# A change to a kernel

A Trainium2 kernel in raw Bass. Each change is traced through the code before it is run; then its result is given, and at the end why.

## The inputs

From the reference program:

~~~python
kernel_name = 'mk_xattn_ffn_d1_seqx_r2_228e2e'
~~~

The reference program's inputs, by name, type and shape:

~~~text
x: float32 [8, 1024, 1024]
ctx_2048: float32 [8, 64, 1024]
mask_BxS2_bk0: bool [8, 64]
L0_ffn_weight: float32 [1024, 1024]
L0_ffn_lora_A: float32 [8, 16, 1024]
L0_ffn_lora_B: float32 [8, 1024, 16]
L0_ffn_router_w: float32 [8, 1024]
~~~

## The kernel

This version passes the check below.

~~~python
import concourse.bass as bass
from concourse import mybir
from contextlib import ExitStack
def xattn_lora_moe_kernel(
    nc: bass.Bass,
    x_in: bass.AP,
    xT_in: bass.AP,
    ctx_in: bass.AP,
    mask_in: bass.AP,
    wT_in: bass.AP,
    bT_in: bass.AP,
    out: bass.AP,
):
    f32 = mybir.dt.float32
    f32r = mybir.dt.float32r
    u8 = mybir.dt.uint8
    u32 = mybir.dt.uint32
    ALU = mybir.AluOpType
    ACT = mybir.ActivationFunctionType
    AX = mybir.AxisListType
    P = 128
    NT, _, D = x_in.shape
    NB, M, _ = ctx_in.shape
    ER, O = bT_in.shape
    WC = wT_in.shape[2]
    LR = WC - O
    E = LR - ER
    R = ER // E
    C = D // P
    HC = C // 2
    H = 512
    TPB = NT // NB
    T2 = 2 * P
    XS = 4
    Q = 4
    QP = P // Q
    DQ = D // Q
    DVE_Q = 1
    ACT_Q = Q - DVE_Q
    EPS = 1e-5
    SCALING = 2.0
    SCALE = float(D) ** -0.5
    MASKED = 1e30
    assert D == 2 * H and O == 2 * H and M * 2 == P and ER == P and TPB % XS == 0
    SIDE = WC // 6 * 2
    W0 = O - 2 * SIDE
    GROUPS = [(0, W0 + LR), (W0 + LR, SIDE), (W0 + LR + SIDE, SIDE)]
    OUTS = [(0, W0), (W0, SIDE), (W0 + SIDE, SIDE)]
    G = len(GROUPS)
    WPARTS = 4
    CP = C // WPARTS
    def count(tile, per, more=0):
        b, j = tile
        return b * (TPB * per) + (j * per + more)
    def after(tile, n):
        return (tile[0], tile[1] + n)
    def exists(tile):
        return not isinstance(tile[0], int) or tile[0] * TPB + tile[1] < NT
    def slot(tile):
        return tile[1] % XS
    def pairs(tile, per, more=0):
        b, j = tile
        return b * (TPB // 2 * per) + (j // 2 * per + more)
    stack = ExitStack()
    with stack:
        def sb(name, shape, dt=f32):
            return stack.enter_context(nc.sbuf_tensor(name, shape, dt))
        def ps(name, shape):
            return stack.enter_context(nc.psum_tensor(name, shape, f32))
        def sem(name):
            return stack.enter_context(nc.semaphore(name))
        w_hi = sb("w_hi", [P, C, WC], f32r)
        w_lo = sb("w_lo", [P, C, WC], f32r)
        b_hi = sb("b_hi", [P, O], f32r)
        b_lo = sb("b_lo", [P, O], f32r)
        w_raw = [sb(f"w_raw{i}", [P, C, GROUPS[0][1]]) for i in range(2)]
        b_raw = sb("b_raw", [P, O])
        ctxT = sb("ctxT", [P, C, 2 * M], f32r)
        ctx_hi = sb("ctx_hi", [P, D], f32r)
        ctx_lo = sb("ctx_lo", [P, D], f32r)
        ctx_raw = sb("ctx_raw", [P, D])
        ctx_centred = sb("ctx_centred", [P, D])
        ctx_stats = sb("ctx_stats", [P, 12])
        ctx_mean_var = sb("ctx_mean_var", [P, 2])
        mask_raw = sb("mask_raw", [P, M], u8)
        mask_f = sb("mask_f", [P, M])
        mask_bias = sb("mask_bias", [P, M])
        any_valid = sb("any_valid", [P, 1])
        x = sb("x", [P, XS, D])
        xn2 = sb("xn2", [P, Q, D // Q])
        xT_raw = sb("xT_raw", [P, 2, C, T2])
        xT_hi = sb("xT_hi", [P, C, T2], f32r)
        xT_lo = sb("xT_lo", [P, C, T2], f32r)
        sT = sb("sT", [P, T2])
        x2T = sb("x2T", [P, C, P])
        xT2_hi = sb("xT2_hi", [P, 2, C, P], f32r)
        xT2_lo = sb("xT2_lo", [P, 2, C, P], f32r)
        ident = sb("ident", [P, P])
        iota8 = sb("iota8", [P, E])
        neg_half = sb("neg_half", [P, 1])
        stats1 = sb("stats1", [P, 12])
        mean_var1 = sb("mean_var1", [P, 2])
        var_eps1 = sb("var_eps1", [P, 1])
        rstd1 = sb("rstd1", [P, 1])
        stats2 = sb("stats2", [P, 12])
        mean_var2 = sb("mean_var2", [P, 2])
        var_eps2 = sb("var_eps2", [P, 1])
        rstd2 = sb("rstd2", [P, 1])
        neg_mean2 = sb("neg_mean2", [P, 1])
        shift2 = sb("shift2", [P, 1])
        s_part = sb("s_part", [P, M])
        s_all = sb("s_all", [P, M])
        neg_max = sb("neg_max", [P, 1])
        e_all = sb("e_all", [P, M])
        e_split = sb("e_split", [P, 2 * M], f32r)
        e_sum = sb("e_sum", [P, 1])
        e_inv = sb("e_inv", [P, 1])
        e_scale = sb("e_scale", [P, 1])
        eT = sb("eT", [P, P], f32r)
        top8 = sb("top8", [P, 8])
        top8_at = sb("top8_at", [P, 8], u32)
        top2_at = sb("top2_at", [P, 2])
        gate_num = sb("gate_num", [P, 2])
        gate_den = sb("gate_den", [P, 1])
        gate_inv = sb("gate_inv", [P, 1])
        gate = sb("gate", [P, 2])
        gate_a = sb("gate_a", [P, E])
        gate_b = sb("gate_b", [P, E])
        w_dense = sb("w_dense", [P, E])
        h = sb("h", [P, ER])
        hT_hi = sb("hT_hi", [P, P], f32r)
        hT_lo = sb("hT_lo", [P, P], f32r)
        base_ps = [[ps(f"base_ps{g}_{k}", [P, H]) for k in range(2 if g == 0 else 1)] for g in range(G)]
        s_ps = ps("s_ps", [P, H])
        h_ps = ps("h_ps", [P, H])
        ro_ps = ps("ro_ps", [P, D])
        st_ps = ro_ps[:, 0:2 * M]
        et_ps = ro_ps[:, H:H + P]
        def base_bank(tile, g):
            return base_ps[g][tile[1] % len(base_ps[g])]
        def lr_ps(tile):
            return base_bank(tile, 0)[:, W0:W0 + LR]
        def half(t, i):
            return t[:, i * H:(i + 1) * H]
        def chunks(t, i):
            return t[:, i * HC:(i + 1) * HC, :].rearrange("p c n -> p (c n)")
        def both_rows(t, i):
            return half(t, i).rearrange("p (c k m) -> p c k m", c=HC, k=2)[:, :, 0, :]
        def c_half(t, i):
            return t[:, i * HC:(i + 1) * HC, :]
        def w_columns(t, g):
            c0, n = GROUPS[g]
            return t[:, :, c0:c0 + n]
        def w_part(t, g, r):
            return w_columns(t, g)[:, r * CP:(r + 1) * CP, :]
        def raw_part(g, r):
            return w_raw[g % 2][:, r * CP:(r + 1) * CP, 0:GROUPS[g][1]]
        x_loaded = [sem(f"x_loaded{s}") for s in range(XS)]
        stored = [sem(f"stored{s}") for s in range(XS)]
        xT_loaded = [sem(f"xT_loaded{i}") for i in range(2)]
        ctx_loaded = [sem(f"ctx_loaded{i}") for i in range(3)]
        w_loaded = [sem(f"w_loaded{g}") for g in range(G)]
        b_loaded = sem("b_loaded")
        constants_ready = sem("constants_ready")
        ident_zeroed = sem("ident_zeroed")
        waits_alone = sem("waits_alone")
        w_hi_done = [sem(f"w_hi_done{g}") for g in range(G)]
        w_split = [sem(f"w_split{g}") for g in range(G)]
        b_hi_done = sem("b_hi_done")
        b_split = sem("b_split")
        ctx_step = sem("ctx_step")
        ctxT_done = sem("ctxT_done")
        ctxT_hi_done = sem("ctxT_hi_done")
        ctxT_split = sem("ctxT_split")
        ctx_hi_done = sem("ctx_hi_done")
        ctx_split = sem("ctx_split")
        mask_step = sem("mask_step")
        ln1_step = sem("ln1_step")
        rstd1_done = sem("rstd1_done")
        xT_hi_done = sem("xT_hi_done")
        xT_split = sem("xT_split")
        sT_done = sem("sT_done")
        sT_copied = sem("sT_copied")
        scores_done = sem("scores_done")
        softmax_step = sem("softmax_step")
        exp_done = sem("exp_done")
        e_split_done = sem("e_split_done")
        eT_done = sem("eT_done")
        eT_copied = sem("eT_copied")
        readout_done = sem("readout_done")
        x1_done = sem("x1_done")
        ln2_step = sem("ln2_step")
        rstd2_done = sem("rstd2_done")
        neg_mean2_done = sem("neg_mean2_done")
        shift2_done = sem("shift2_done")
        xn2_act_done = sem("xn2_act_done")
        xn2_dve_done = sem("xn2_dve_done")
        x2T_done = sem("x2T_done")
        x2T_hi_done = sem("x2T_hi_done")
        x2T_split = sem("x2T_split")
        lr_done = sem("lr_done")
        router_step = sem("router_step")
        gate_exp_done = sem("gate_exp_done")
        h_done = sem("h_done")
        hT_done = sem("hT_done")
        hT_hi_done = sem("hT_hi_done")
        hT_split = sem("hT_split")
        base_done = sem("base_done")
        FREE = 2 * G
        out_done = sem("out_done")
        block = stack.enter_context(nc.Block())
        def w_low(engine, g, r):
            engine.wait_ge(w_hi_done[g], r + 1)
            engine.tensor_tensor(w_part(w_lo, g, r), raw_part(g, r), w_part(w_hi, g, r).bitcast(f32),
                                 ALU.subtract).then_inc(w_split[g], 1)
        @block.sync
        def _(sp):
            def load_x(tile):
                b, j = tile
                sp.dma_start(x[:, slot(tile), :], x_in[b * TPB + j]).then_inc(x_loaded[slot(tile)], 16)
            def load_xT(tile):
                b, j = tile
                k = j // 2 % 2
                sp.dma_start(xT_raw[:, k], xT_in[b * (TPB // 2) + j // 2]).then_inc(xT_loaded[k], 16)
            def load_ctx(b):
                sp.dma_start(ctx_raw[0:M, :], ctx_in[b]).then_inc(ctx_loaded[0], 16)
                sp.dma_start(ctx_raw[M:P, :], ctx_in[b]).then_inc(ctx_loaded[1], 16)
                sp.dma_start(mask_raw[:, :], mask_in[b].partition_broadcast(P)).then_inc(ctx_loaded[2], 16)
            def load_w(g):
                c0, n = GROUPS[g]
                sp.dma_start(w_raw[g % 2][:, :, 0:n], wT_in[:, :, c0:c0 + n]).then_inc(w_loaded[g], 16)
            load_ctx(0)
            load_xT((0, 0))
            load_x((0, 0))
            load_w(0)
            load_w(1)
            load_x((0, 1))
            load_xT((0, 2))
            sp.wait_ge(w_split[0], WPARTS)
            load_w(2)
            load_x((0, 2))
            sp.dma_start(b_raw[:, :], bT_in).then_inc(b_loaded, 16)
            load_x((0, 3))
            def step(tile):
                b, j = tile
                if j % 2 == 0 and exists(after(tile, 4)):
                    sp.wait_ge(xT_split, pairs(tile, 2, 2))
                    load_xT(after(tile, 4))
                sp.wait_ge(out_done, count(tile, G, FREE + G))
                sp.dma_start(out[b * TPB + j], x[:, slot(tile), :]).then_inc(stored[slot(tile)], 16)
                if exists(after(tile, XS)):
                    sp.wait_ge(stored[slot(tile)], b * (16 * TPB // XS) + 16 * (j // XS + 1))
                    load_x(after(tile, XS))
                if j == 0 and exists((b, TPB)):
                    sp.wait_ge(ctx_split, b + 1)
                    sp.wait_ge(mask_step, b * 3 + 3)
                    load_ctx(b + 1)
            with sp.Fori(0, NB - 1) as b:
                for j in range(TPB):
                    step((b, j))
            for j in range(TPB):
                step((NB - 1, j))
            for s in range(XS):
                sp.wait_ge(stored[s], 16 * NT // XS)
        @block.gpsimd
        def _(pool):
            pool.memset(ident[:, :], 0.0).then_inc(ident_zeroed, 1)
            pool.wait_ge(ident_zeroed, 1)
            pool.affine_select(out=ident[:, :], in_=ident[:, :], compare_op=ALU.not_equal, fill=1.0,
                               base=0, pattern=[[-1, P]], channel_multiplier=1).then_inc(constants_ready, 1)
            for e in range(E):
                pool.memset(iota8[:, e:e + 1], float(e)).then_inc(constants_ready, 1)
            pool.memset(gate_num[:, 0:1], 1.0).then_inc(constants_ready, 1)
            pool.memset(neg_half[:, :], -0.5).then_inc(constants_ready, 1)
            pool.wait_ge(constants_ready, E + 3)
            def rstd(tile, var_eps, out_, steps, done):
                pool.wait_ge(steps, count(tile, 4, 4))
                pool.tensor_tensor(out_[:, :], var_eps[:, :], neg_half[:, :], ALU.pow).then_inc(done, 1)
            def norm1(tile):
                rstd(tile, var_eps1, rstd1, ln1_step, rstd1_done)
            def norm2(tile):
                rstd(tile, var_eps2, rstd2, ln2_step, rstd2_done)
                pool.wait_ge(neg_mean2_done, count(tile, 1, 1))
                pool.wait_ge(rstd2_done, count(tile, 1, 1))
                pool.tensor_tensor(shift2[:, :], neg_mean2[:, :], rstd2[:, :], ALU.mult).then_inc(shift2_done, 1)
            def xT_low(tile, i):
                pool.wait_ge(xT_hi_done, pairs(tile, 2, i + 1))
                pool.tensor_tensor(c_half(xT_lo, i), c_half(xT_raw[:, tile[1] // 2 % 2], i),
                                   c_half(xT_hi, i).bitcast(f32), ALU.subtract).then_inc(xT_split, 1)
            def step(tile):
                if tile[1] % 2 == 1 and exists(after(tile, 3)):
                    for i in range(2):
                        xT_low(after(tile, 3), i)
                if exists(after(tile, 2)):
                    norm1(after(tile, 2))
                    norm2(after(tile, 2))
            norm1((0, 0))
            norm1((0, 1))
            norm2((0, 0))
            norm2((0, 1))
            for i in range(2):
                xT_low((0, 2), i)
            for r in range(WPARTS):
                w_low(pool, G - 1, r)
            with pool.Fori(0, NB - 1) as b:
                for j in range(TPB):
                    step((b, j))
            for j in range(TPB):
                step((NB - 1, j))
        @block.scalar
        def _(act):
            def ctxT_high(b):
                for i in range(2):
                    act.wait_ge(ctxT_done, b * 2 + i + 1)
                    act.copy(ctxT[:, i * HC:(i + 1) * HC, 0:M], both_rows(ro_ps, i)).then_inc(ctxT_hi_done, 1)
            def ctx_high(b):
                act.wait_ge(ctx_loaded[0], b * 16 + 16)
                act.wait_ge(ctx_loaded[1], b * 16 + 16)
                act.wait_ge(readout_done, count((b, 0), 2))
                act.copy(ctx_hi[:, :], ctx_raw[:, :]).then_inc(ctx_hi_done, 1)
            def xT_high(tile, i):
                b, j = tile
                k = j // 2 % 2
                act.wait_ge(xT_loaded[k], b * (16 * TPB // 4) + 16 * (j // 4 + 1))
                act.wait_ge(sT_done, pairs(tile, 1))
                act.copy(c_half(xT_hi, i), c_half(xT_raw[:, k], i)).then_inc(xT_hi_done, 1)
            def sT_copy(tile):
                act.wait_ge(sT_done, pairs(tile, 1, 1))
                act.wait_ge(scores_done, count(tile, 1))
                act.copy(sT[:, :], s_ps[:, 0:T2]).then_inc(sT_copied, 1)
            def softmax_exp(tile):
                act.wait_ge(softmax_step, count(tile, 5, 3))
                act.wait_ge(e_split_done, count(tile, 1))
                act.wait_ge(x1_done, count(tile, 2))
                act.wait_ge(eT_done, count(tile, 1))
                act.activation(e_all[:, :], s_all[:, :], ACT.Exp, bias=neg_max[:, :],
                               accum_out=e_sum[:, :]).then_inc(exp_done, 1)
                act.activation(e_split[:, 0:M], s_all[:, :], ACT.Exp, bias=neg_max[:, :]).then_inc(exp_done, 1)
            def eT_copy(tile):
                act.wait_ge(eT_done, count(tile, 1, 1))
                act.wait_ge(readout_done, count(tile, 2))
                act.copy(eT[:, :], et_ps).then_inc(eT_copied, 1)
            def norm2(tile, g):
                rows = slice(g * QP, (g + 1) * QP)
                if g == 0:
                    act.wait_ge(shift2_done, count(tile, 1, 1))
                for a in range(DVE_Q, Q):
                    act.activation(xn2[a * QP:(a + 1) * QP, g, :], x[rows, slot(tile), a * DQ:(a + 1) * DQ],
                                   ACT.Identity, bias=shift2[rows, :], scale=rstd2[rows, :]).then_inc(xn2_act_done, 1)
            def x2T_high(tile):
                act.wait_ge(x2T_done, count(tile, Q, Q))
                for i in range(2):
                    act.copy(chunks(xT2_hi[:, tile[1] % 2], i), chunks(x2T, i)).then_inc(x2T_hi_done, 1)
            def gate_exp(tile):
                act.wait_ge(router_step, count(tile, 9, 1))
                act.activation(gate_num[:, 1:2], top8[:, 0:1], ACT.Exp, bias=top8[:, 1:2],
                               scale=-1.0).then_inc(gate_exp_done, 1)
            def hT_high(tile):
                act.wait_ge(hT_done, count(tile, 1, 1))
                act.copy(hT_hi[:, :], h_ps[:, 0:P]).then_inc(hT_hi_done, 1)
            def w_high(g, r):
                act.wait_ge(w_loaded[g], 16)
                act.copy(w_part(w_hi, g, r), raw_part(g, r)).then_inc(w_hi_done[g], 1)
            def step(tile):
                b, j = tile
                nxt, nxt2 = after(tile, 1), after(tile, 2)
                if j % 2 == 1 and exists(after(tile, 3)):
                    for i in range(2):
                        xT_high(after(tile, 3), i)
                if j == TPB - 2 and exists((b, TPB)):
                    ctx_high(b + 1)
                for g in range(Q):
                    if exists(nxt):
                        norm2(nxt, g)
                    if g == 1:
                        if j == TPB - 3 and exists((b, TPB)):
                            ctxT_high(b + 1)
                        gate_exp(tile)
                        if j % 2 == 0 and exists(nxt2):
                            sT_copy(nxt2)
                if exists(nxt2):
                    softmax_exp(nxt2)
                hT_high(tile)
                if exists(nxt2):
                    eT_copy(nxt2)
                if exists(nxt):
                    x2T_high(nxt)
            act.wait_ge(constants_ready, E + 3)
            ctx_high(0)
            xT_high((0, 0), 0)
            ctxT_high(0)
            xT_high((0, 0), 1)
            w_high(0, 0)
            w_high(0, 1)
            sT_copy((0, 0))
            w_high(0, 2)
            softmax_exp((0, 0))
            w_high(0, 3)
            eT_copy((0, 0))
            w_high(1, 0)
            softmax_exp((0, 1))
            eT_copy((0, 1))
            for g in range(Q):
                norm2((0, 0), g)
            w_high(1, 1)
            x2T_high((0, 0))
            for r in range(2, WPARTS):
                w_high(1, r)
            for i in range(2):
                xT_high((0, 2), i)
            for r in range(WPARTS):
                w_high(2, r)
            act.wait_ge(b_loaded, 16)
            act.copy(b_hi[:, :], b_raw[:, :]).then_inc(b_hi_done, 1)
            with act.Fori(0, NB - 1) as b:
                for j in range(TPB):
                    step((b, j))
            for j in range(TPB):
                step((NB - 1, j))
        @block.vector
        def _(dve):
            def mask(b):
                dve.wait_ge(ctx_loaded[2], b * 16 + 16)
                dve.tensor_copy(mask_f[:, :], mask_raw[:, :]).then_inc(mask_step, 1)
                dve.wait_ge(mask_step, b * 3 + 1)
                dve.tensor_scalar(mask_bias[:, :], mask_f[:, :], -1.0, MASKED, ALU.add, ALU.mult)\
                   .then_inc(mask_step, 1)
                dve.reduce_max(any_valid[:, :], mask_f[:, :], AX.X).then_inc(mask_step, 1)
            def ctx_norm_stats(b):
                dve.wait_ge(ctx_loaded[0], b * 16 + 16)
                dve.wait_ge(ctx_loaded[1], b * 16 + 16)
                for i in range(2):
                    dve.bn_stats(ctx_stats[:, 6 * i:6 * i + 6], half(ctx_raw, i)).then_inc(ctx_step, 1)
                dve.wait_ge(ctx_step, b * 4 + 2)
                dve.sem_inc(waits_alone, 1)
                dve.bn_aggr(ctx_mean_var[:, :], ctx_stats[:, :]).then_inc(ctx_step, 1)
            def ctx_centre(b):
                dve.wait_ge(ctx_step, b * 4 + 3)
                dve.tensor_scalar(ctx_centred[:, :], ctx_raw[:, :], ctx_mean_var[:, 0:1], None, ALU.subtract)\
                   .then_inc(ctx_step, 1)
            def ctxT_low(b):
                for i in range(2):
                    c = slice(i * HC, (i + 1) * HC)
                    dve.wait_ge(ctxT_hi_done, b * 2 + i + 1)
                    dve.tensor_tensor(ctxT[:, c, M:2 * M], both_rows(ro_ps, i), ctxT[:, c, 0:M].bitcast(f32),
                                      ALU.subtract).then_inc(ctxT_split, 1)
            def ctx_low(b):
                dve.wait_ge(ctx_hi_done, b + 1)
                dve.tensor_tensor(ctx_lo[:, :], ctx_raw[:, :], ctx_hi[:, :].bitcast(f32),
                                  ALU.subtract).then_inc(ctx_split, 1)
            def norm_stats(tile, stats, mean_var, var_eps, steps, times):
                for i in range(2):
                    dve.bn_stats(stats[:, 6 * i:6 * i + 6], half(x[:, slot(tile), :], i)).then_inc(steps, 1)
                dve.wait_ge(steps, count(tile, 4, 2))
                dve.sem_inc(waits_alone, 1)
                dve.bn_aggr(mean_var[:, :], stats[:, :]).then_inc(steps, 1)
                dve.wait_ge(steps, count(tile, 4, 3))
                dve.tensor_scalar(var_eps[:, :], mean_var[:, 1:2], EPS, times, ALU.add, ALU.mult).then_inc(steps, 1)
            def norm1_stats(tile):
                b, j = tile
                dve.wait_ge(x_loaded[slot(tile)], b * (16 * TPB // XS) + 16 * (j // XS + 1))
                norm_stats(tile, stats1, mean_var1, var_eps1, ln1_step, SCALE ** -2)
            def xT_low(tile, i):
                dve.wait_ge(xT_hi_done, pairs(tile, 2, i + 1))
                dve.tensor_tensor(c_half(xT_lo, i), c_half(xT_raw[:, tile[1] // 2 % 2], i),
                                  c_half(xT_hi, i).bitcast(f32), ALU.subtract).then_inc(xT_split, 1)
            def softmax_scores(tile):
                b, j = tile
                if j % TPB == 0:
                    dve.wait_ge(mask_step, b * 3 + (j // TPB * 3 + 3))
                dve.wait_ge(rstd1_done, count(tile, 1, 1))
                dve.wait_ge(scores_done, count(tile, 1, 1))
                dve.scalar_tensor_tensor(out=s_part[:, :], in0=st_ps[:, M:2 * M], scalar=rstd1[:, :],
                                         in1=mask_bias[:, :], op0=ALU.mult, op1=ALU.add).then_inc(softmax_step, 1)
                dve.wait_ge(softmax_step, count(tile, 5, 1))
                dve.scalar_tensor_tensor(out=s_all[:, :], in0=st_ps[:, 0:M], scalar=rstd1[:, :],
                                         in1=s_part[:, :], op0=ALU.mult, op1=ALU.add).then_inc(softmax_step, 1)
                dve.wait_ge(softmax_step, count(tile, 5, 2))
                dve.tensor_reduce(out=neg_max[:, :], in_=s_all[:, :], axis=AX.X, op=ALU.max,
                                  negate=True).then_inc(softmax_step, 1)
            def softmax_split(tile):
                dve.wait_ge(exp_done, count(tile, 2, 2))
                dve.tensor_tensor(e_split[:, M:2 * M], e_all[:, :], e_split[:, 0:M].bitcast(f32),
                                  ALU.subtract).then_inc(e_split_done, 1)
                dve.reciprocal(e_inv[:, :], e_sum[:, :]).then_inc(softmax_step, 1)
                dve.wait_ge(softmax_step, count(tile, 5, 4))
                dve.tensor_tensor(e_scale[:, :], e_inv[:, :], any_valid[:, :], ALU.mult).then_inc(softmax_step, 1)
            def add_readout(tile):
                dve.wait_ge(softmax_step, count(tile, 5, 5))
                for i in range(2):
                    xh = half(x[:, slot(tile), :], i)
                    dve.wait_ge(readout_done, count(tile, 2, i + 1))
                    dve.scalar_tensor_tensor(out=xh, in0=half(ro_ps, i), scalar=e_scale[:, :], in1=xh,
                                             op0=ALU.mult, op1=ALU.add).then_inc(x1_done, 1)
            def norm2_stats(tile):
                dve.wait_ge(x1_done, count(tile, 2, 2))
                norm_stats(tile, stats2, mean_var2, var_eps2, ln2_step, 1.0)
                dve.tensor_scalar(neg_mean2[:, :], mean_var2[:, 0:1], -1.0, None, ALU.mult).then_inc(neg_mean2_done, 1)
            def norm2(tile, g):
                rows = slice(g * QP, (g + 1) * QP)
                if g == 0:
                    dve.wait_ge(rstd2_done, count(tile, 1, 1))
                for a in range(DVE_Q):
                    dve.tensor_scalar(xn2[a * QP:(a + 1) * QP, g, :], x[rows, slot(tile), a * DQ:(a + 1) * DQ],
                                      mean_var2[rows, 0:1], rstd2[rows, :], ALU.subtract, ALU.mult)\
                       .then_inc(xn2_dve_done, 1)
            def x2_transposes(tile, quadrants):
                for g in quadrants:
                    dve.wait_ge(xn2_dve_done, count(tile, Q * DVE_Q, DVE_Q * (g + 1)))
                    dve.wait_ge(xn2_act_done, count(tile, Q * ACT_Q, ACT_Q * (g + 1)))
                    dve.transpose(x2T[:, :, g * QP:(g + 1) * QP], xn2[:, g, :].rearrange("p (c n) -> p c n", n=QP))\
                       .then_inc(x2T_done, 1)
            def x2T_low(tile):
                k = tile[1] % 2
                for i in range(2):
                    dve.wait_ge(x2T_hi_done, count(tile, 2, i + 1))
                    dve.tensor_tensor(chunks(xT2_lo[:, k], i), chunks(x2T, i), chunks(xT2_hi[:, k], i).bitcast(f32),
                                      ALU.subtract).then_inc(x2T_split, 1)
            def router_top(tile):
                logits = lr_ps(tile)[:, ER:LR]
                dve.wait_ge(lr_done, count(tile, 1, 1))
                dve.sem_inc(waits_alone, 1)
                dve.max(top8[:, :], logits).then_inc(router_step, 1)
                dve.wait_ge(router_step, count(tile, 9, 1))
                dve.sem_inc(waits_alone, 1)
                dve.max_index(top8_at[:, :], top8[:, :], logits).then_inc(router_step, 1)
                dve.wait_ge(router_step, count(tile, 9, 2))
                dve.tensor_copy(top2_at[:, :], top8_at[:, 0:2]).then_inc(router_step, 1)
            def router_gate(tile):
                nxt = after(tile, 1)
                dve.wait_ge(gate_exp_done, count(tile, 1, 1))
                dve.tensor_scalar_add(gate_den[:, :], gate_num[:, 1:2], 1.0).then_inc(router_step, 1)
                if exists(nxt):
                    norm2(nxt, 2)
                dve.wait_ge(router_step, count(tile, 9, 4))
                dve.reciprocal(gate_inv[:, :], gate_den[:, :]).then_inc(router_step, 1)
                if exists(nxt):
                    norm2(nxt, 3)
                dve.wait_ge(router_step, count(tile, 9, 5))
                dve.tensor_scalar(gate[:, :], gate_num[:, :], gate_inv[:, :], SCALING, ALU.mult, ALU.mult)\
                   .then_inc(router_step, 1)
                dve.wait_ge(router_step, count(tile, 9, 6))
                dve.tensor_scalar(gate_a[:, :], iota8[:, :], top2_at[:, 0:1], gate[:, 0:1], ALU.is_equal, ALU.mult)\
                   .then_inc(router_step, 1)
                dve.tensor_scalar(gate_b[:, :], iota8[:, :], top2_at[:, 1:2], gate[:, 1:2], ALU.is_equal, ALU.mult)\
                   .then_inc(router_step, 1)
                dve.wait_ge(router_step, count(tile, 9, 8))
                dve.tensor_tensor(w_dense[:, :], gate_a[:, :], gate_b[:, :], ALU.add).then_inc(router_step, 1)
                dve.wait_ge(router_step, count(tile, 9, 9))
                dve.tensor_tensor(h[:, :].rearrange("p (e r) -> p e r", r=R),
                                  lr_ps(tile)[:, 0:ER].rearrange("p (e r) -> p e r", r=R),
                                  w_dense[:, :].unsqueeze(2).to_broadcast([P, E, R]),
                                  ALU.mult).then_inc(h_done, 1)
            def hT_low(tile):
                dve.wait_ge(hT_hi_done, count(tile, 1, 1))
                dve.tensor_tensor(hT_lo[:, :], h_ps[:, 0:P], hT_hi[:, :].bitcast(f32),
                                  ALU.subtract).then_inc(hT_split, 1)
            def add_base(tile, g):
                o0, n = OUTS[g]
                xg = x[:, slot(tile), o0:o0 + n]
                dve.wait_ge(base_done, count(tile, G, g + 1))
                dve.tensor_tensor(xg, base_bank(tile, g)[:, 0:n], xg, ALU.add).then_inc(out_done, 1)
            def step(tile):
                b, j = tile
                nxt, nxt2 = after(tile, 1), after(tile, 2)
                if exists(nxt2):
                    norm1_stats(nxt2)
                if j == TPB - 2 and exists((b, TPB)):
                    mask(b + 1)
                    ctx_low(b + 1)
                router_top(tile)
                if exists(nxt):
                    norm2(nxt, 0)
                    norm2(nxt, 1)
                if j == TPB - 3 and exists((b, TPB)):
                    ctxT_low(b + 1)
                router_gate(tile)
                if exists(nxt2):
                    softmax_scores(nxt2)
                if exists(nxt):
                    x2_transposes(nxt, range(Q - 1))
                if exists(nxt2):
                    softmax_split(nxt2)
                if exists(nxt):
                    x2_transposes(nxt, range(Q - 1, Q))
                hT_low(tile)
                if j == TPB - 5 and exists((b, TPB)):
                    ctx_norm_stats(b + 1)
                if j == TPB - 4 and exists((b, TPB)):
                    ctx_centre(b + 1)
                if exists(nxt):
                    x2T_low(nxt)
                if exists(nxt2):
                    add_readout(nxt2)
                    norm2_stats(nxt2)
                for g in range(G):
                    add_base(tile, g)
            dve.sem_inc(out_done, FREE)
            dve.wait_ge(constants_ready, E + 3)
            ctx_norm_stats(0)
            ctx_centre(0)
            xT_low((0, 0), 0)
            ctxT_low(0)
            xT_low((0, 0), 1)
            ctx_low(0)
            mask(0)
            norm1_stats((0, 0))
            w_low(dve, 0, 0)
            softmax_scores((0, 0))
            norm1_stats((0, 1))
            softmax_split((0, 0))
            w_low(dve, 0, 1)
            add_readout((0, 0))
            norm2_stats((0, 0))
            softmax_scores((0, 1))
            for g in range(Q):
                norm2((0, 0), g)
            softmax_split((0, 1))
            for r in range(2, WPARTS):
                w_low(dve, 0, r)
            x2_transposes((0, 0), range(Q))
            add_readout((0, 1))
            x2T_low((0, 0))
            norm2_stats((0, 1))
            for r in range(WPARTS):
                w_low(dve, 1, r)
            dve.wait_ge(b_hi_done, 1)
            dve.tensor_tensor(b_lo[:, :], b_raw[:, :], b_hi[:, :].bitcast(f32), ALU.subtract).then_inc(b_split, 1)
            with dve.Fori(0, NB - 1) as b:
                for j in range(TPB):
                    step((b, j))
            for j in range(TPB):
                step((NB - 1, j))
        @block.tensor
        def _(pe):
            def three(out_, a_hi, a_lo, w_h, w_l, start, stop, again=False):
                pe.matmul(out_, a_hi, w_h, start=start, stop=False, skip_group_check=again)
                pe.matmul(out_, a_hi, w_l, start=False, stop=False, skip_group_check=again)
                return pe.matmul(out_, a_lo, w_h, start=False, stop=stop, skip_group_check=again)
            def transposes(ps_, src, done):
                for c in range(C):
                    mm = pe.transpose(ps_[:, c * P:(c + 1) * P], src[:, c * P:(c + 1) * P], ident[:, :])
                    if c % HC == HC - 1:
                        mm.then_inc(done, 1)
            def ctx_transposes(b):
                pe.wait_ge(ctx_step, b * 4 + 4)
                transposes(ro_ps, ctx_centred, ctxT_done)
            def pair_scores(tile):
                b, j = tile
                if j % TPB == 0:
                    pe.wait_ge(ctxT_split, b * 2 + (j // TPB * 2 + 2))
                pe.wait_ge(xT_split, pairs(tile, 2, 2))
                for c in range(C):
                    pe.matmul(s_ps[:, 0:T2], ctxT[:, c, :], xT_hi[:, c, :], start=(c == 0), stop=False)
                    mm = pe.matmul(s_ps[:, 0:T2], ctxT[:, c, :], xT_lo[:, c, :], start=False, stop=(c == C - 1))
                mm.then_inc(sT_done, 1)
            def scores(tile):
                k = tile[1] % 2
                pe.wait_ge(sT_copied, pairs(tile, 1, 1))
                pe.wait_ge(x1_done, count(tile, 2))
                pe.transpose(st_ps, sT[:, k * P:(k + 1) * P], ident[:, :]).then_inc(scores_done, 1)
            def e_transpose(tile):
                pe.wait_ge(e_split_done, count(tile, 1, 1))
                pe.transpose(et_ps, e_split[:, :].bitcast(f32), ident[:, :]).then_inc(eT_done, 1)
            def readout(tile):
                b, j = tile
                if j % TPB == 0:
                    pe.wait_ge(ctx_split, b + j // TPB + 1)
                pe.wait_ge(eT_copied, count(tile, 1, 1))
                for i in range(2):
                    pe.matmul(half(ro_ps, i), eT[:, :], half(ctx_hi, i), start=True, stop=False)
                    pe.matmul(half(ro_ps, i), eT[:, :], half(ctx_lo, i), start=False, stop=True)\
                      .then_inc(readout_done, 1)
            def base(tile, g, chunks_):
                k = tile[1] % 2
                ps_ = base_bank(tile, g)[:, 0:GROUPS[g][1]]
                if chunks_[0] == 0:
                    if tile[1] == 0:
                        pe.wait_ge(w_split[g], WPARTS)
                    pe.wait_ge(out_done, count(tile, G, FREE - len(base_ps[g]) * G + g + 1))
                for c in chunks_:
                    if g == 0 and c % HC == 0:
                        pe.wait_ge(x2T_split, count(tile, 2, c // HC + 1))
                    mm = three(ps_, xT2_hi[:, k, c, :], xT2_lo[:, k, c, :], w_columns(w_hi, g)[:, c, :],
                               w_columns(w_lo, g)[:, c, :], c == 0, g == 0 and c == C - 1)
                if g == 0 and c == C - 1:
                    mm.then_inc(lr_done, 1)
            def h_transpose(tile):
                pe.wait_ge(h_done, count(tile, 1, 1))
                pe.transpose(h_ps[:, 0:P], h[:, :], ident[:, :]).then_inc(hT_done, 1)
            def lora_second(tile, g):
                o0, n = OUTS[g]
                if tile[1] == 0:
                    pe.wait_ge(b_split, 1)
                pe.wait_ge(hT_split, count(tile, 1, 1))
                three(base_bank(tile, g)[:, 0:n], hT_hi[:, :], hT_lo[:, :], b_hi[:, o0:o0 + n], b_lo[:, o0:o0 + n],
                      False, True, again=(g == 0)).then_inc(base_done, 1)
            def step(tile):
                b, j = tile
                nxt, nxt2 = after(tile, 1), after(tile, 2)
                base(tile, 0, range(C))
                if j == TPB - 3 and exists((b, TPB)):
                    pe.wait_ge(x1_done, count(nxt, 2, 2))
                    ctx_transposes(b + 1)
                if j % 2 == 0 and exists(nxt2):
                    pair_scores(nxt2)
                base(tile, 1, range(5))
                if exists(nxt2):
                    if j == TPB - 3 and exists((b, TPB)):
                        pe.wait_ge(ctxT_split, b * 2 + 4)
                    scores(nxt2)
                base(tile, 1, range(5, C))
                h_transpose(tile)
                c = 2 if j % 2 == 0 else 5
                base(tile, 2, range(c))
                if exists(nxt2):
                    e_transpose(nxt2)
                base(tile, 2, range(c, c + 2))
                if exists(nxt2):
                    readout(nxt2)
                base(tile, 2, range(c + 2, C))
                for g in range(G):
                    lora_second(tile, g)
            pe.wait_ge(constants_ready, E + 3)
            ctx_transposes(0)
            pair_scores((0, 0))
            scores((0, 0))
            e_transpose((0, 0))
            readout((0, 0))
            scores((0, 1))
            e_transpose((0, 1))
            readout((0, 1))
            with pe.Fori(0, NB - 1) as b:
                for j in range(TPB):
                    step((b, j))
            for j in range(TPB):
                step((NB - 1, j))
def kernel(x, ctx_2048, mask_BxS2_bk0, L0_ffn_weight, L0_ffn_lora_A, L0_ffn_lora_B, L0_ffn_router_w):
    import numpy as np
    import concourse.bacc as bacc
    from concourse import mybir as mb
    from concourse.bass_utils import run_bass_kernel_spmd
    P = 128
    def by_contraction(a):
        n, d = a.shape
        return np.ascontiguousarray(a.T.reshape(d // P, P, n).transpose(1, 0, 2))
    def by_quadrants(a):
        n, d = a.shape
        return np.ascontiguousarray(a.T.reshape(4, d // P, P // 4, n).transpose(0, 2, 1, 3).reshape(P, d // P, n))
    x, ctx, mask = np.asarray(x), np.asarray(ctx_2048), np.asarray(mask_BxS2_bk0)
    weight, lora_a, lora_b, router = (
        np.asarray(a) for a in (L0_ffn_weight, L0_ffn_lora_A, L0_ffn_lora_B, L0_ffn_router_w))
    B, S, D = x.shape
    E, R, _ = lora_a.shape
    O = weight.shape[0]
    w0 = O - 2 * ((O + E * R + E) // 6 * 2)
    arrays = {
        "x": np.ascontiguousarray(x.reshape(B * S // P, P, D)),
        "xT": np.stack([by_contraction(rows) for rows in x.reshape(B * S // (2 * P), 2 * P, D)]),
        "ctx": np.ascontiguousarray(ctx),
        "mask": np.ascontiguousarray(mask),
        "wT": by_quadrants(np.concatenate([weight[:w0], lora_a.reshape(E * R, D), router, weight[w0:]])),
        "bT": np.ascontiguousarray(lora_b.transpose(0, 2, 1).reshape(E * R, O)),
    }
    nc = bacc.Bacc("TRN2", target_bir_lowering=False, num_devices=1)
    args = [nc.dram_tensor(f"in_{n}", a.shape, mb.dt.from_np(a.dtype), kind="ExternalInput").ap()
            for n, a in arrays.items()]
    out = nc.dram_tensor("out", (B * S // P, P, O), mb.dt.float32, kind="ExternalOutput").ap()
    xattn_lora_moe_kernel(nc, *args, out)
    r = run_bass_kernel_spmd(nc, [{f"in_{n}": a for n, a in arrays.items()}], core_ids=[0])
    return r.results[0]["out"].reshape(B, S, O)
~~~

## The check

Each version is built for the chip and then run in the instruction-level simulator with its race detector on. The run must end, and the outputs must be finite and agree with the reference within bounds. A version can fail by a data race, a semaphore race, a deadlock, NaN or inf, wrong values, a read of memory that it has not written, or a refusal by the build. The simulator fills memory that was never written with NaN and refuses most reads of bytes that still belong to an earlier tile.

## Change 1, to the kernel above

~~~diff
--- before.py
+++ after.py
@@ -233,9 +233,9 @@
             load_xT((0, 0))
             load_x((0, 0))
             load_w(0)
-            load_w(1)
             load_x((0, 1))
             load_xT((0, 2))
+            load_w(1)
             sp.wait_ge(w_split[0], WPARTS)
             load_w(2)
             load_x((0, 2))
@@ -295,11 +295,13 @@
                     norm1(after(tile, 2))
                     norm2(after(tile, 2))
             norm1((0, 0))
+            for r in range(WPARTS):
+                w_low(pool, 0, r)
             norm1((0, 1))
             norm2((0, 0))
-            norm2((0, 1))
             for i in range(2):
                 xT_low((0, 2), i)
+            norm2((0, 1))
             for r in range(WPARTS):
                 w_low(pool, G - 1, r)
             with pool.Fori(0, NB - 1) as b:
@@ -397,17 +399,17 @@
             softmax_exp((0, 0))
             w_high(0, 3)
             eT_copy((0, 0))
+            for i in range(2):
+                xT_high((0, 2), i)
             w_high(1, 0)
             softmax_exp((0, 1))
-            eT_copy((0, 1))
             for g in range(Q):
                 norm2((0, 0), g)
-            w_high(1, 1)
+                if g == 1:
+                    eT_copy((0, 1))
             x2T_high((0, 0))
-            for r in range(2, WPARTS):
+            for r in range(1, WPARTS):
                 w_high(1, r)
-            for i in range(2):
-                xT_high((0, 2), i)
             for r in range(WPARTS):
                 w_high(2, r)
             act.wait_ge(b_loaded, 16)
@@ -602,27 +604,24 @@
             xT_low((0, 0), 0)
             ctxT_low(0)
             xT_low((0, 0), 1)
+            norm1_stats((0, 0))
+            mask(0)
             ctx_low(0)
-            mask(0)
-            norm1_stats((0, 0))
-            w_low(dve, 0, 0)
             softmax_scores((0, 0))
+            softmax_split((0, 0))
             norm1_stats((0, 1))
-            softmax_split((0, 0))
-            w_low(dve, 0, 1)
             add_readout((0, 0))
             norm2_stats((0, 0))
             softmax_scores((0, 1))
+            softmax_split((0, 1))
             for g in range(Q):
                 norm2((0, 0), g)
-            softmax_split((0, 1))
-            for r in range(2, WPARTS):
-                w_low(dve, 0, r)
+            w_low(dve, 1, 0)
+            add_readout((0, 1))
             x2_transposes((0, 0), range(Q))
-            add_readout((0, 1))
             x2T_low((0, 0))
             norm2_stats((0, 1))
-            for r in range(WPARTS):
+            for r in range(1, WPARTS):
                 w_low(dve, 1, r)
             dve.wait_ge(b_hi_done, 1)
             dve.tensor_tensor(b_lo[:, :], b_raw[:, :], b_hi[:, :].bitcast(f32), ALU.subtract).then_inc(b_split, 1)
~~~

### Trace

1. Hunks in order.
 - Sync: `load_w(1)` moves behind `load_x((0, 1))` and `load_xT((0, 2))`, still before `sp.wait_ge(w_split[0], WPARTS)`. Touches `w_raw[1]`, `w_loaded[1]`.
 - Pool: four `w_low(pool, 0, r)` follow `norm1((0, 0))`; `xT_low((0, 2), i)` moves ahead of `norm2((0, 1))`. Touches `w_lo`, `w_split[0]`, `xT_lo`, `xT_split`, `shift2`, `rstd2`.
 - Scalar: `xT_high((0, 2), i)` moves up behind `eT_copy((0, 0))`; `eT_copy((0, 1))` moves between g=1 and g=2 of `norm2((0, 0), g)`; `w_high(1, 1)` moves behind `x2T_high((0, 0))`.
 - Vector: `w_low(dve, 0, *)` is removed; `norm1_stats((0, 0))`, `mask(0)` and `ctx_low(0)` are permuted; `softmax_split` moves directly behind `softmax_scores` for both tiles; `w_low(dve, 1, 0)` and `add_readout((0, 1))` come before `x2_transposes`.

2. Sync. Every load that a prologue engine needs before `w_split[0]` reaches 4 must precede the wait: ctx, `xT_raw[0]`, x slot 0, group 0. These calls, and those for x slot 1, `xT_raw[1]` and group 1, seven in all, stand above it. Then `load_w(2)` overwrites `w_raw[0]`. Its readers are ACT `w_high(0, r)` and now Pool `w_low(0, r)`. Each Pool subtract waits `w_hi_done[0] >= r + 1` and increments `w_split[0]`, so the value 4 stands behind all four copies and all four subtracts.

3. Who increments `w_split[0]`? Only Pool, four times; the DVE calls for group 0 are all gone. `w_split[1]` gets one from r=0 and three from `range(1, WPARTS)`, all on DVE. `w_split[2]` stays on Pool. Counts are 4, 4, 4, with no part written twice, and PE's `pe.wait_ge(w_split[g], WPARTS)` is met.
 Operands of the new Pool instruction: `w_lo`, `w_raw[0]`, `w_hi`, all SBUF and of the form already used for group 2. The Trainium skill on the GPSIMD engine bars only PSUM here. Raw bytes are landed: `w_hi_done[0]` follows ACT's wait on `w_loaded[0]`.

4. Does Pool stalled in `w_low(pool, 0, 3)` block something ACT needs to reach `w_high(0, 3)`? ACT order: `w_high(0,0)`, `w_high(0,1)`, `sT_copy((0,0))`, `w_high(0,2)`, `softmax_exp((0,0))`, `w_high(0,3)`. The exponent waits `softmax_step >= 3`, from DVE `softmax_scores((0, 0))`, which waits `rstd1_done >= 1`, `scores_done >= 1` and `mask_step >= 3`. The first is Pool's `norm1((0, 0))`, ahead of the subtracts; the mask precedes on DVE; the score transpose needs `sT_copied`, ahead on ACT. The chain ends without returning to Pool's subtracts.

5. DVE next: `softmax_split((0, 0))` waits `exp_done >= 2`, from that same exponent; then `norm1_stats((0, 1))` brings `ln1_step` to 8. Pool `norm1((0, 1))` overwrites `rstd1` after 8. Has tile 0 finished reading it? `softmax_scores((0, 0))` waits `softmax_step >= 2` before its reduce, so both reads of `rstd1` complete before `norm1_stats((0, 1))`. `var_eps1` is rewritten only after `rstd1_done >= 1` was waited on. The `softmax_step` sequence is still 1–3, 4–5, 6–8, 9–10.

6. `add_readout((0, 0))` needs `readout_done` 1 and 2: PE `e_transpose` after `e_split_done >= 1`, ACT `eT_copy((0, 0))`, PE `readout` after `ctx_split >= 1`, met by `ctx_low(0)` earlier on DVE. `norm2_stats((0, 0))` gives `ln2_step` 4 and `neg_mean2_done` 1.

7. ACT's early `xT_high((0, 2), i)`: it waits `xT_loaded[1] >= 16` and `sT_done >= 1`. It overwrites `xT_hi`, read by PE `pair_scores((0, 0))` and DVE `xT_low((0, 0))`. PE waited `xT_split >= 2` before those matmuls, so both readers lie behind `sT_done` 1. Pool's `xT_low((0, 2), i)` waits `xT_hi_done` 3 and 4, so `xT_lo` is free likewise, and `xT_split` goes to 3 and 4 strictly after DVE's 1 and 2. No wait can be met by a wrong increment.

8. Second tile. `softmax_scores((0, 1))` waits `rstd1_done >= 2` (Pool after `w_low(0,3)`, freed in step 4) and `scores_done >= 2` (PE after `x1_done >= 2`). ACT before `softmax_exp((0, 1))` has only `xT_high` and `w_high(1, 0)`, both waiting on loads issued above sync's wait. The exponent waits `softmax_step >= 8`, `e_split_done >= 1`, `x1_done >= 2`, `eT_done >= 1`, protecting `e_sum` and `e_split`. DVE `softmax_split((0, 1))` then waits `exp_done >= 4`. `e_scale` is rewritten after `add_readout((0, 0))`, whose completion `norm2_stats` waited for through `x1_done >= 2`.

9. Is there a cycle around the moved `eT_copy((0, 1))`? DVE `add_readout((0, 1))` now precedes `x2_transposes((0, 0))`. It needs `readout_done` 3 and 4, hence `eT_copied >= 2`, hence ACT past `norm2((0, 0), 1)`. That needs `shift2_done >= 1`: Pool `norm2((0, 0))`, after `norm1((0, 1))`, needing only `ln2_step` 4 and `neg_mean2_done` 1 from step 6. `eT_done >= 2` needs `e_split_done >= 2`, earlier on DVE. `w_low(dve, 1, 0)` waits `w_hi_done[1] >= 1`, and `w_high(1, 0)` stands before `softmax_exp((0, 1))`. ACT `x2T_high` waits on transposes that follow, but `eT_copy` is ahead of it. The graph is acyclic.

10. PSUM banks of `ro_ps`. `et_ps` lies in the second bank, `st_ps` in the first. While ACT copies `et_ps`, PE waits on `eT_copied`, and DVE touches `ro_ps` only after `readout_done`. `readout((0, 1), i)` finishes half i before DVE reads it; the other half is another bank. The PSUM page's rule about two engines on one bank × quadrant is kept.

11. `norm2` state. Does Pool `norm2((0, 1))` overwrite `rstd2` or `shift2` while ACT's `norm2((0, 0))` reads? It waits `ln2_step >= 8`, from `norm2_stats((0, 1))`, which follows `x2_transposes((0, 0), range(Q))` with its `xn2_act_done` waits up to 12. DVE's own reads are behind `xn2_dve_done` 4. `neg_mean2` is rewritten after the same waits, and those imply `shift2_done` 1.

12. Neighbours. `w_low(dve, 1, 0)` has two SBUF inputs both starting in quadrant 0, so the Vector page's hang condition has no first instruction here. `mask(0)` still feeds `any_valid` and `mask_bias` behind `mask_step >= 3`.

13. Tail: Pool reaches `w_low(2, r)` after `norm2((0, 1))`; ACT's `w_high(2, r)` waits `w_loaded[2]`, freed by Pool's four early subtracts. DVE `w_low(1, 1..3)` follows ACT `w_high(1, 1..3)`, after `x2T_high`. Loop entry counts equal the earlier ones: `rstd1_done` 2, `shift2_done` 2, `xT_split` 4, `x1_done` 4. Middle and last trips run unchanged code.

14. Forecast: no fault found. The riskiest new access is Pool's write of `xT_lo` and ACT's early write of `xT_hi` for pair 2, closed by `act.wait_ge(sT_done, pairs(tile, 1))`; the riskiest ordering is `eT_copy((0, 1))` inside `norm2`, closed by Pool's `norm2((0, 0))` depending on nothing later. A pass is expected.

Verdict before the run: it passes the check (chance of passing: 93 in 100).

### Result

The version passed the check.

## Why change 1 passed

A near version failed with a data race:

~~~text
RaceCondition: Single-core race (core 0)
WRITE(rstd2) without proper synchronization with prior op READ(rstd2) which is Activation instruction #28, but this WRITE is only synchronized with Activation instructions through #25.
Prior Instruction I-568 : ACT Activation out=[dt.float32@xn2_set+98816:[[1024, 32], [1, 256]]] in=[dt.float32@x_set+262912:[[4096, 32], [1, 256]], dt.float32@shift2_set+64:[[1, 32], [1, 1]], dt.float32@rstd2_set+64:[[1, 32], [1, 1]], 0] func=ActivationFunctionType.Identity  update:S[xn2_act_done]++1
[cut]
~~~

From that version to this one:

~~~diff
--- before.py
+++ after.py
@@ -619,7 +619,7 @@
             w_low(dve, 1, 0)
             add_readout((0, 1))
-            norm2_stats((0, 1))
             x2_transposes((0, 0), range(Q))
             x2T_low((0, 0))
+            norm2_stats((0, 1))
             for r in range(1, WPARTS):
                 w_low(dve, 1, r)
~~~

The place that could most easily have broken is `rstd2`. Pool's `norm2((0, 1))` rewrites it while ACT's `norm2((0, 0), g)` still reads it as `scale=rstd2[rows, :]`. Before that write Pool waits only for `ln2_step` 8, from DVE's `norm2_stats((0, 1))`; its wait for `neg_mean2_done` 2, from the same call, stands after the write of `rstd2` and before that of `shift2`. So protection depends on where that call stands. Here it follows `x2_transposes((0, 0), range(Q))`, whose last wait is `xn2_act_done >= 12`. With Q = 4 and ACT_Q = 3, that covers all twelve ACT reads.

The near version put `norm2_stats((0, 1))` directly after `add_readout((0, 1))`. The only late ACT event behind that is `eT_copy((0, 1))`, placed by the change after g == 1, so only g = 0 and 1 are ordered. The message fits: offset `rstd2_set+64` means rows 64 onward, g = 2, and `xn2_set+98816` = 96 × 1024 + 512 means a = 3, g = 2. That is the third activation after `eT_copy`: #28 against "through #25" (that #25 is `eT_copy` is likely, by counting). The rule, from the code and message: a rewrite must be ordered behind every reader's completion. The unchanged kernel, like the version that passed, calls `x2_transposes((0, 0), range(Q))` before `norm2_stats((0, 1))`. The near version on a chip: not run.

The trace in hindsight. Step 11 decided it: it asked whether Pool rewrites `rstd2` or `shift2` under ACT's reads and closed it with the `xn2_act_done` waits up to 12, which recount as 4 × 3. Step 14 ranked `xT_hi` and the moved `eT_copy((0, 1))` above `rstd2`, though the near run shows `rstd2` is the place that one reordered call breaks. The pass settles in the simulator the acyclic order of steps 4 to 9 and the semaphore counts of step 3. No step rested on left-out lines.

To carry over. When a copy or activation is moved into the middle of a group of ACT reads, check which of those reads a later wait chain still covers before another engine rewrites their scalar operand. Here the wait for the whole group must precede the statistics that release the rewrite.
